# A change to a kernel

A Trainium2 kernel in raw Bass for eight cores. Each change is traced through the code before it is run; then its result is given, and at the end why.

## The inputs

From the reference program:

~~~python
kernel_name = 'mk_prb_d1_jaxref_1024_7b6613'
~~~

The reference program's inputs, by name, type and shape, before any split over the cores:

~~~text
L0_attn_x: float32 [16, 2048, 1024]
L0_attn_wq: float32 [1024, 1024]
L0_attn_wk: float32 [1024, 1024]
L0_attn_wv: float32 [1024, 1024]
L0_attn_wo: float32 [1024, 1024]
L0_attn_pope_bias: float32 [16, 64]
L0_ffn_cn_w1: float32 [1024, 1024]
L0_ffn_cn_b1: float32 [1024]
L0_ffn_cn_w2: float32 [1024, 512]
L0_ffn_cn_b2: float32 [512]
L0_ffn_cn_w3: float32 [512, 256]
L0_ffn_cn_b3: float32 [256]
L0_ffn_cn_w4: float32 [256, 1]
L0_ffn_cn_b4: float32 [1]
L0_ffn_gc_w1: float32 [1024, 512]
L0_ffn_gc_b1: float32 [512]
L0_ffn_gc_w2: float32 [512, 256]
L0_ffn_gc_b2: float32 [256]
L0_ffn_gc_w3: float32 [256, 1]
L0_ffn_gc_b3: float32 [1]
L0_ffn_adaptive_range: float32 [1]
~~~

## The kernel

This version passes the check below. Parts that the changes do not touch are left out, as marked.

~~~python
import numpy as np
import ml_dtypes
import concourse.bass as bass
import concourse.mybir as mybir
from concourse.bass_utils import run_bass_kernel_spmd
F32 = mybir.dt.float32
BF16 = mybir.dt.bfloat16
AF = mybir.ActivationFunctionType
ALU = mybir.AluOpType
AX = mybir.AxisListType
PI = float(np.pi)
S, BATCH, DM, NH = 2048, 2, 1024, 16
D = DM // NH
CK = DM // 128
NP = NH // 2
TB = S // 128
SQC = 1024
QT = 512
NCH = S // QT
VD = D + 2
VW = NP * VD
C_B1, C_B2, C_B3, C_GB1, C_GB2, C_B4, C_GB3, C_AR, C_POPE, N_SM = 0, 8, 12, 14, 18, 20, 21, 22, 23, 31
class Order:
    def __init__(self):
        self.stages = []
        self.uses = {}
        self.counts = {}
        self.index = {}
        self.place = {}
        self.w = 0
    def add(self, kind, *key, bank=None):
        self.counts[kind] = self.counts.get(kind, 0) + 1
        self.index[(kind,) + key] = self.counts[kind]
        if bank:
            self.uses[bank] = self.uses.get(bank, 0) + 1
            self.place[(kind,) + key] = (bank, self.uses[bank])
        self.stages.append((kind, key))
    def wbank(self):
        self.w += 1
        return f"w{self.w % 2}"
    def nth(self, kind, *key):
        return self.index[(kind,) + key]
    def at(self, kind, *key):
        return self.place[(kind,) + key]
def order_of_work():
    o = Order()
    def qk_unit(s, j, w, ch):
        got = [("qk", s, j, w, ch, c) for c in range(CK)]
        got.append(("qexp", s, j, w, ch))
        got.append(("ln1p", s, j, w, ch))
        if ch % 2:
            got.append(("rope", s, j, w, ch // 2))
        return got
    def v_unit(s, half, tb):
        return [("v", s, half, tb, c) for c in range(CK)] + [("vev", s, half, tb)]
    def put(st):
        first = st[0] in ("qk", "v") and st[-1] == 0
        o.add(*st, bank=o.wbank() if first else None)
    def pv(s, n, turns):
        j, i = n // 64, n % 64
        key = (s, j, i // 32, i // 16 % 2, i % 16)
        if i % 16 == 0:
            o.add("pvstart", *key[:4], bank="pv0")
            o.uses["pv1"] = o.uses.get("pv1", 0) + 1
        o.add("pv", *key)
        if i % 16 == 15:
            o.add("evac", *key[:4])
            if key[2]:
                turns.append((s, j, key[3]))
    def attention(s):
        turns = []
        def turn():
            o.add("otr", *turns.pop(0), bank=o.wbank())
        def turn_then_put(st):
            if turns and st[0] in ("qk", "v") and st[-1] == 0:
                turn()
            put(st)
        for j in range(NP):
            fills = []
            if j + 1 < NP:
                for u in range(8):
                    fills += qk_unit(s, j + 1, u // 4, u % 4)
                    if j < 4 and u % 2:
                        fills += v_unit(s, 1, 4 * j + u // 2)
            k = 0
            while k < len(fills):
                if fills[k][0] == "ln1p":
                    tail = [fills.pop(k)]
                    if k < len(fills) and fills[k][0] == "rope":
                        tail.append(fills.pop(k))
                    k = min(k + 2, len(fills))
                    fills[k:k] = tail
                    k += len(tail)
                else:
                    k += 1
            side = {}
            if j == 0:
                side.setdefault(0, []).append(("ld_wv", s, 1))
            if j + 2 < NP:
                side.setdefault(0, []).append(("ld_wqk", s, j + 2))
            if j == 0:
                side.setdefault(0, []).append(("ones1", s))
            if j + 1 < NP:
                for r, i in enumerate((9, 10, 11, 27)):
                    side.setdefault(i, []).append(("ktab", s, j + 1, r))
            if j == 1:
                for c, i in enumerate((12, 15, 29, 31, 45, 47, 60, 62)):
                    side.setdefault(i, []).append(("gcsum", s, c))
            if s == 0 and 2 <= j < 6:
                for b in range(4):
                    tb = 4 * (j - 2) + b
                    side.setdefault(0 + 16 * b, []).append(("ldu", tb, 0))
                    side.setdefault(12 + 16 * b, []).append(("stat", 1, tb))
            if s == 0 and j == 6:
                side.setdefault(10, []).append(("rstd", 1))
            if j == NP - 1:
                side.setdefault(0, []).extend([("ld_w1", s), ("ld_wo", s), ("ld_gw1", s)])
                side.setdefault(40, []).append(("gc1", s))
            mm = [k for k, st in enumerate(fills) if st[0] in ("qk", "v")]
            total, given, pos, held = len(mm), 0, 0, []
            for i in range(64):
                n = j * 64 + i
                o.add("score", s, j, i // 32, i // 16 % 2, i % 16)
                ahead = 0
                while i % 16 == 2 and ahead < 4 and given < total and n > 2:
                    if fills[pos][0] in ("qk", "v"):
                        given += 1
                        ahead += 1
                    turn_then_put(fills[pos])
                    pos += 1
                if n >= 2:
                    pv(s, n - 2, turns)
                for st in side.get(i, ()):
                    if st[0] == "ldu":
                        o.add(*st, bank=f"u{st[1] % 2}")
                    elif st[0] == "gc1":
                        o.add(*st, bank=o.wbank())
                    else:
                        o.add(*st)
                if j == NP - 1 and i % 16 == 6 and turns:
                    turn()
                target = min(total, -(-total * (i + 1) // 60))
                while given < target or (pos < len(fills) and fills[pos][0] not in ("qk", "v")):
                    if fills[pos][0] in ("qk", "v"):
                        given += 1
                    if fills[pos][0] == "rope" and i % 16 in (14, 15, 0):
                        held.append(fills[pos])
                    else:
                        turn_then_put(fills[pos])
                    pos += 1
                while held and i % 16 not in (14, 15, 0):
                    put(held.pop(0))
            for st in held + fills[pos:]:
                put(st)
        for n in (NP * 64 - 2, NP * 64 - 1):
            pv(s, n, turns)
    def lnorm(s, tb):
        o.add("lnorm", s, tb)
        o.add("lntr", s, tb, bank=f"s{tb % 2}")
    for s in range(BATCH):
        o.add("ld_wv", s, 0)
        o.add("ld_wqk", s, 0)
        if s:
            o.add("ld_wqk", s, 1)
        o.add("vones", s)
        if s == 0:
# ... lines 167 to 173 left out
            def value_unit(t):
                if values and values[0] < t:
                    for st in v_unit(s, 0, values.pop(0)):
                        put(st)
                    return True
# ... lines 179 to 237 left out
        def unit(kind, q, ob):
            o.add(kind, s, q, ob, bank=o.wbank())
# ... lines 240 to 253 left out
        def fill(units):
            for kind, *key in units:
                if kind == "wo":
                    tb, h = key
                    while h == 0 and tb - 2 in due:
                        flush()
                    o.add("wo", s, tb, h, bank=f"s{tb % 2}" if h == 0 else None)
                    if h:
                        due.append(tb)
                else:
                    unit(kind, *key)
        def norm(tb):
            if s == 0:
                o.add("lnorm", 1, tb)
                if tb + 1 < TB:
                    o.add("ldu", tb + 1, 1, bank="u0")
        def norm_out(tb):
            if s == 0:
                o.add("lntr", 1, tb, bank=f"s{tb % 2}")
        def wo(tb):
            return [("wo", tb, 0), ("wo", tb, 1)]
        def vu(kind, q, lo=0, hi=CK):
            return [(kind, q, ob) for ob in range(lo, hi)]
# ... lines 277 to 285 left out
            def take(n):
                got, pool[:] = pool[:n], pool[n:]
                return got
# ... lines 289 to 340 left out
def build_program():
    nc = bass.Bass("TRN2", target_bir_lowering=False)
    def inp(name, shape):
        return nc.dram_tensor(name, shape, F32, kind="ExternalInput").ap()
# ... lines 345 to 352 left out
    out_d = nc.dram_tensor("out", [BATCH, S, DM], F32, kind="ExternalOutput").ap()
# ... lines 354 to 359 left out
    A = nc.alloc_sbuf_tensor
# ... lines 361 to 373 left out
    cf = [[A(f"cf{p}_{n}", [128, 4], F32) for n in ("m", "al", "be", "m1", "m2", "s", "br", "nbr", "mr", "k1", "k2")] for p in range(2)]
    regions = {}
    top = 0
    for name, size in (("xn", 32), ("ai", 16), ("v0", 24), ("v1", 24), ("qk", 32), ("tab", 24), ("w", 16), ("pt", 6), ("pvs", 8), ("u", 8), ("ex", 8)):
        regions[name] = top
        top += size * 1024
    base, _ = nc.bump_sbuf(top)
    def R(name, region, at, width, dtype):
        return nc.alloc_sbuf_tensor_at(name, [128, width], dtype, offset=base + regions[region] + at)
    K = 1024
    xn = R("xn", "xn", 0, CK * S, BF16)
    ai = [R(f"ai{j}", "ai" if j < 4 else "v0", (j % 4) * 4 * K, S, BF16) for j in range(NP)]
    V = [R("V0", "v0", 0, TB * VW, BF16), R("V1", "v1", 0, TB * VW, BF16)]
    lx = [R(f"lx{i}", "v1", i * 4 * K, DM, F32) for i in range(6)]
    xt = [R(f"xt{i}", "v1", i * 8 * K, DM, F32) for i in range(2)]
    yt = [R(f"yt{i}", "v1", i * 8 * K + 4 * K, DM, F32) for i in range(2)]
    nw1 = R("nw1", "v1", 16 * K, 4 * DM, BF16)
    qe = [[R(f"qe{p}_{h}", "qk", p * 16 * K + h * 4 * K, S, BF16) for h in range(2)] for p in range(2)]
    ke = [[R(f"ke{p}_{h}", "qk", p * 16 * K + 8 * K + h * 4 * K, S, BF16) for h in range(2)] for p in range(2)]
    gw1 = R("gw1", "qk", 0, CK * 512, F32)
    h1 = [R("h1A", "v0", 16 * K, CK * QT, BF16), R("h1B", "qk", 0, CK * QT, BF16)]
    h2, h3 = R("h2", "qk", 8 * K, 4 * QT, BF16), R("h3", "qk", 12 * K, 2 * QT, BF16)
    tz = R("tz", "qk", 14 * K, QT, F32)
    ut_ = [R("ua", "qk", 16 * K, CK * QT, BF16), R("ub", "pvs", 0, CK * QT, BF16)]
    vt_ = [R("va", "qk", 24 * K, CK * QT, BF16), R("vb", "ex", 0, CK * QT, BF16)]
    mx = [R("mx0", "pt", 4 * K, 2 * QT, BF16), R("mx1", "u", 4 * K, 2 * QT, BF16)]
    alb = R("alb", "u", 6 * K, QT, BF16)
    Tc, Ts = R("Tc", "tab", 0, S, BF16), R("Ts", "tab", 4 * K, S, BF16)
    TcK, TsK = R("TcK", "tab", 8 * K, S, BF16), R("TsK", "tab", 12 * K, S, BF16)
    mag = [R(f"mag{i}", "tab", (16 + 2 * i) * K, 1024, BF16) for i in range(2)]
    etmp = R("etmp", "tab", 20 * K, 1024, F32)
    woT = R("woT", "tab", 0, CK * DM, BF16)
    w2t = R("w2t", "tab", 16 * K, CK * 512, BF16)
    wqk = [R(f"wqk{i}", "w", i * 4 * K, 2 * CK * 128, BF16) for i in range(2)]
    wvt = R("wvt", "w", 8 * K, CK * 512, BF16)
    w1t = R("w1t", "w", 0, CK * DM, BF16)
    pt = [R(f"pt{i}", "pt", i * 2 * K, SQC, BF16) for i in range(3)]
    xnb = [R(f"xnb{i}", "pt", i * 2 * K, DM, BF16) for i in range(2)]
    att = [R(f"att{i}", "pvs", i * 2 * K, SQC, BF16) for i in range(2)]
    rec = [R(f"rec{i}", "pvs", (4 + i) * K, TB // 2, F32) for i in range(2)]
    ut = [R(f"ut{i}", "u", i * 4 * K, DM, F32) for i in range(2)]
    ps_s = [nc.alloc_psum_tensor(f"ps_s{i}", [128, 1024], F32) for i in range(2)]
    ps_pv = [nc.alloc_psum_tensor(f"ps_pv{i}", [128, 512], F32) for i in range(2)]
    ps_w = [nc.alloc_psum_tensor(f"ps_w{i}", [128, 512], F32) for i in range(2)]
    o = order_of_work()
    nth, at = o.nth, o.at
    LAST = TB * 4 * NP
    names = ("tabs_ld ident_ld small_ld wsm_ld wv_ld wqk_ld0 wqk_ld1 w1_ld wo_ld w2_ld gw1_ld "
             "l0_ld l1_ld l2_ld l3_ld l4_ld l5_ld u0_ld u1_ld x0_ld x1_ld out0_st out1_st "
             "w0_full w0_free w1_full w1_free s0_full s0_free s1_full s1_free pv0_full pv0_free pv1_full pv1_free "
             "score_full exp_done pv_done qexp_done ln1p_done rope_done ktab_done ones_done "
             "eps_set ang_done trig_a trig_done bst_done mv_done rln_done rs_done lnorm_done "
             "rcp_done gcsum_done hg_done gtmp_done cA_done cB_done "
             "tz_done cb_done tzt_done ct_done mix_step mix_done mixg_done al_step negw_done coef_step coef_done y_done twist_done").split()
    sem = {n: nc.alloc_semaphore(n) for n in names}
    def pw(bank):
        return ps_w[int(bank[1])]
    def pe_program(pe):
        def free(bank, n):
            if n > 1:
                pe.wait_ge(sem[f"{bank}_free"], n - 1)
        pe.wait_ge(sem["ident_ld"], 16)
        for kind, key in o.stages:
            if kind == "lntr":
# ... lines 438 to 442 left out
                for c in range(CK):
                    mm = pe.transpose(dst[:, c * 128:(c + 1) * 128], xnb[tb % 2][:, c * 128:(c + 1) * 128], ident[:])
                mm.then_inc(sem[f"{bank}_full"], 1)
            elif kind == "v":
                s, half, tb, c = key
                bank, n = at("v", s, half, tb, 0)
                if c == 0:
                    if tb == 0:
                        pe.wait_ge(sem["wv_ld"], 16 * nth("ld_wv", s, half))
                    if half == 0:
                        b, k = at("lntr", s, tb)
                        pe.wait_ge(sem[f"{b}_free"], k)
                    free(bank, n)
                mm = pe.matmul(pw(bank)[:], xn[:, c * S + tb * 128:c * S + (tb + 1) * 128], wvt[:, c * 512:(c + 1) * 512],
                               start=(c == 0), stop=(c == CK - 1))
                if c == CK - 1:
                    mm.then_inc(sem[f"{bank}_full"], 1)
            elif kind == "qk":
                s, j, w, ch, c = key
                bank, n = at("qk", s, j, w, ch, 0)
                if c == 0:
                    pe.wait_ge(sem[f"wqk_ld{j % 2}"], 16 * (s * 4 + j // 2 + 1))
                    if j == 0:
                        for tb in (4 * ch + 2, 4 * ch + 3):
                            b, k = at("lntr", s, tb)
                            pe.wait_ge(sem[f"{b}_free"], k)
                    free(bank, n)
                mm = pe.matmul(pw(bank)[:], wqk[j % 2][:, (w * CK + c) * 128:(w * CK + c + 1) * 128],
                               xn[:, c * S + ch * 512:c * S + (ch + 1) * 512], start=(c == 0), stop=(c == CK - 1))
                if c == CK - 1:
                    mm.then_inc(sem[f"{bank}_full"], 1)
            elif kind == "score":
                s, j, hh, sq, blk = key
                n = nth("score", *key)
                if hh == 0 and blk == 0:
                    pe.wait_ge(sem["rope_done"], max(nth("rope", s, j, 1, 1), nth("rope", s, j, 0, sq)))
# ... lines 479 to 483 left out
                    pe.wait_ge(sem["exp_done"], n - 2)
# ... lines 485 to 488 left out
                mm.then_inc(sem["score_full"], 1)
# ... lines 490 to 492 left out
                pe.wait_ge(sem["exp_done"], n)
                if blk == 0 and hh == 0 and sq == 0 and j % 4 == 0:
                    pe.wait_ge(sem["ones_done"], 2 * s + 1 + j // 4)
# ... lines 496 to 511 left out
                    mm.then_inc(sem["pv_done"], 1)
# ... lines 513 to 582 left out
            elif kind == "f3":
                s, q, it, ob = key
                bank, n = at(kind, *key)
                if ob == 0:
                    for kk in (2, 3):
                        hb, hn = at("f2", s, q, it, kk)
                        pe.wait_ge(sem[f"{hb}_free"], hn)
                free(bank, n)
                for k in range(4):
                    mm = pe.matmul(pw(bank)[:], w3t[:, k * 256 + ob * 128:k * 256 + (ob + 1) * 128], h2[:, k * QT:(k + 1) * QT],
                                   start=(k == 0), stop=(k == 3))
                mm.then_inc(sem[f"{bank}_full"], 1)
            elif kind in ("f4b", "f4t"):
                s, q, it = key
                bank, n = at(kind, *key)
                for kk in range(2):
                    hb, hn = at("f3", s, q, it, kk)
                    pe.wait_ge(sem[f"{hb}_free"], hn)
                free(bank, n)
                if kind == "f4b":
                    for k in range(2):
                        mm = pe.matmul(ps_pv[0][:], w4r[:, k * 128:(k + 1) * 128], h3[:, k * QT:(k + 1) * QT], start=(k == 0), stop=(k == 1))
                else:
                    for b in range(4):
                        for k in range(2):
                            mm = pe.matmul(ps_pv[1][:, b:b + 1], h3[:, k * QT + b * 128:k * QT + (b + 1) * 128], w4r[:, k * 128:k * 128 + 1],
                                           start=(k == 0), stop=(k == 1))
                mm.then_inc(sem[f"{bank}_full"], 1)
            elif kind == "wo":
                s, tb, h = key
                bank, n = at("wo", s, tb, 0)
                if h == 0:
                    if tb == 0:
                        pe.wait_ge(sem["wo_ld"], 16 * (s + 1))
                        for sq in range(2):
                            b, k = at("otr", s, NP - 1, sq)
                            pe.wait_ge(sem[f"{b}_free"], k)
                    free(bank, n)
                for c in range(CK):
                    mm = pe.matmul(ps_s[tb % 2][:, h * 512:(h + 1) * 512], ai[c][:, tb * 128:(tb + 1) * 128],
                                   woT[:, c * DM + h * 512:c * DM + (h + 1) * 512], start=(c == 0), stop=(c == CK - 1))
                if h:
                    mm.then_inc(sem[f"{bank}_full"], 1)
    s_used, v_bank, pv1_off, gone = {}, {}, {}, {"s0": 0, "s1": 0}
    for kind, key in o.stages:
        if (kind,) + key in o.place:
            b, n = at(kind, *key)
            gone[b] = n
            if kind == "v":
                v_bank[key[:3]] = (b, n)
        if kind == "score" and key[1:] == (0, 0, 0, 0):
            s_used[(kind,) + key] = (gone["s0"], gone["s1"])
        if kind == "pvstart" and key[1:] == (0, 0, 0):
            pv1_off[key[0]] = gone.get("pv1", 0) + 1 - gone["pv0"]
    def act_program(act):
        act.wait_ge(sem["ang_done"], 2)
        act.activation(sinb[:], ang[:], AF.Sin, bias=epsc[:, 2:3], scale=1.0)
        act.activation(negb[:], ang[:], AF.Abs, bias=epsc[:, 2:3], scale=1.0).then_inc(sem["trig_a"], 1)
        act.wait_ge(sem["trig_a"], 1)
        act.activation(cosb[:], negb[:], AF.Sin, bias=epsc[:, 1:2], scale=-1.0).then_inc(sem["trig_a"], 1)
        n_rln = 0
        for kind, key in o.stages:
            if kind == "stat" and key[0] == 0 or kind == "rstd":
                if kind == "stat":
                    s, tb = key
                    lo, hi, need = tb, tb + 1, nth("stat", s, tb)
                else:
                    lo, hi, need = TB, 2 * TB, nth("stat", 1, TB - 1)
                act.wait_ge(sem["mv_done"], need)
                act.activation(rs[:, lo:hi], mv[:, 2 * lo + 1:2 * hi:2], AF.Ln, bias=epsc[:, 0:1], scale=1.0).then_inc(sem["rln_done"], 1)
                n_rln += 1
                act.wait_ge(sem["rln_done"], n_rln)
                act.activation(rs[:, lo:hi], rs[:, lo:hi], AF.Exp, bias=0.0, scale=-0.5).then_inc(sem["rs_done"], 1)
            elif kind == "lntr":
                s, tb = key
                bank, n = at(kind, *key)
                act.wait_ge(sem[f"{bank}_full"], n)
                src = ps_s[tb % 2].bitcast(BF16)[:, 0:CK * 128].rearrange("p (c t) -> p c t", c=CK)
                dst = xn[:].rearrange("p (c t) -> p c t", c=CK)[:, :, tb * 128:(tb + 1) * 128]
                act.copy(dst, src).then_inc(sem[f"{bank}_free"], 1)
            elif kind == "vev" and key[1] == 0:
                s, half, tb = key
                bank, n = at("v", s, half, tb, 0)
                act.wait_ge(sem[f"{bank}_full"], n)
                dst = V[0][:, tb * VW:(tb + 1) * VW].rearrange("p (h d) -> p h d", d=VD)[:, :, 0:D]
                act.copy(dst, pw(bank)[:].rearrange("p (h d) -> p h d", d=D)).then_inc(sem[f"{bank}_free"], 1)
            elif kind == "qexp":
                s, j, w, ch = key
                bank, n = at("qk", s, j, w, ch, 0)
                act.wait_ge(sem[f"{bank}_full"], n)
                if nth(kind, *key) > 2:
                    act.wait_ge(sem["ln1p_done"], nth(kind, *key) - 2)
                e = nth(kind, *key) % 2 * 512
                act.activation(etmp[:, e:e + 512], pw(bank)[:], AF.Exp, bias=0.0, scale=1.0).then_inc(sem[f"{bank}_free"], 1)
            elif kind == "ln1p":
                s, j, w, ch = key
                n = nth(kind, *key)
                bank, k = at("qk", s, j, w, ch, 0)
                act.wait_ge(sem[f"{bank}_free"], k)
                half = nth("rope", s, j, w, ch // 2)
                if half > 2:
                    act.wait_ge(sem["rope_done"], half - 2)
                e, to = nth(kind, *key) % 2 * 512, ch % 2 * 512
                act.activation(mag[half % 2][:, to:to + 512], etmp[:, e:e + 512], AF.Ln, bias=1.0, scale=1.0).then_inc(sem["ln1p_done"], 1)
            elif kind == "score":
                s, j, hh, sq, blk = key
                n = nth("score", *key)
                act.wait_ge(sem["score_full"], n)
                if n > 3:
                    pb, pn = (n - 4) // 16, (n - 4) % 16
                    if pn == 15:
                        act.wait_ge(sem["pv1_full"], pv1_uses[pb])
                    else:
                        act.wait_ge(sem["pv_done"], (n - 3) - (n - 3) // 16)
                act.activation(pt[(n - 1) % 3][:], ps_s[blk % 2][:], AF.Exp, bias=-8.0, scale=0.125).then_inc(sem["exp_done"], 1)
            elif kind == "gca":
                (s,) = key
                b, k = at("gc1", s)
                act.wait_ge(sem[f"{b}_free"], k)
                for ob in range(4):
                    g = act.activation(hg1[:, ob:ob + 1], hgp[:, ob:ob + 1], AF.Gelu, bias=sm[:, C_GB1 + ob:C_GB1 + ob + 1], scale=1.0 / S)
                g.then_inc(sem["hg_done"], 1)
            elif kind == "gcb":
                (s,) = key
                act.wait_ge(sem["pv1_full"], at("gc2", s)[1])
                act.activation(hg2[:, 0:1], ps_pv[1][:, 0:1], AF.Gelu, bias=sm[:, C_GB2:C_GB2 + 1], scale=1.0)
                act.activation(hg2[:, 1:2], ps_pv[1][:, 1:2], AF.Gelu, bias=sm[:, C_GB2 + 1:C_GB2 + 2], scale=1.0).then_inc(sem["pv1_free"], 1)
            elif kind == "gcc":
                (s,) = key
                act.wait_ge(sem["pv1_full"], at("gc3", s)[1])
                if s:
                    act.wait_ge(sem["cA_done"], s)
                act.activation(tgf[:], ps_pv[1][:, 0:1], AF.Tanh, bias=gtmp[:, 0:1], scale=0.5).then_inc(sem["pv1_free"], 1)
            elif kind == "u":
                s, q, ob = key
                bank, n = at(kind, *key)
                act.wait_ge(sem[f"{bank}_full"], n)
                act.activation(h1[q % 2][:, ob * QT:(ob + 1) * QT], pw(bank)[:], AF.Gelu, bias=sm[:, C_B1 + ob:C_B1 + ob + 1], scale=1.0)
                act.copy(ut_[q % 2][:, ob * QT:(ob + 1) * QT], pw(bank)[:]).then_inc(sem[f"{bank}_free"], 1)
            elif kind == "mix":
                s, q, it, g = key
# ... lines 724 to 726 left out
                for e in range(2):
                    ob = 2 * g + e
                    act.activation(h1[q % 2][:, ob * QT:(ob + 1) * QT], src[:, e * QT:(e + 1) * QT], AF.Gelu,
                                   bias=sm[:, C_B1 + ob:C_B1 + ob + 1], scale=1.0).then_inc(sem["mixg_done"], 1)
            elif kind in ("f2", "f3"):
                s, q, it, ob = key
                bank, n = at(kind, *key)
                dst, off = {"f2": (h2, C_B2), "f3": (h3, C_B3)}[kind]
                act.wait_ge(sem[f"{bank}_full"], n)
                act.activation(dst[:, ob * QT:(ob + 1) * QT], pw(bank)[:], AF.Gelu, bias=sm[:, off + ob:off + ob + 1], scale=1.0).then_inc(sem[f"{bank}_free"], 1)
            elif kind == "f4b":
                s, q, it = key
                bank, n = at(kind, *key)
                act.wait_ge(sem["pv0_full"], n)
                if nth(kind, *key) > 1:
                    act.wait_ge(sem["cb_done"], nth(kind, *key) - 1)
                act.activation(tz[:], ps_pv[0][:], AF.Tanh, bias=gtmp2[:], scale=0.5).then_inc(sem["pv0_free"], 1)
            elif kind == "f4t":
                s, q, it = key
                bank, n = at(kind, *key)
                act.wait_ge(sem["pv1_full"], n)
                if nth(kind, *key) > 2:
                    act.wait_ge(sem["ct_done"], nth(kind, *key) - 2)
                act.activation(tzt[q % 2][:], ps_pv[1][:, 0:4], AF.Tanh, bias=gtmp2[:], scale=0.5).then_inc(sem["pv1_free"], 1)
            elif kind == "fin1":
                s, tb = key
# ... lines 753 to 764 left out
    for kind, key in o.stages:
# ... lines 766 to 768 left out
    for kind, key in o.stages:
        if kind == "mix":
            mix_steps[key] = nth(kind, *key)
    def prev_chunk(s, q):
        return (s, q - 1) if q else (s - 1, NCH - 1)
    def dve_program(v):
# ... lines 775 to 785 left out
        for kind, key in o.stages:
# ... lines 787 to 792 left out
            elif kind == "ktab":
# ... lines 794 to 797 left out
                if r == 0:
                    if j == 0:
                        v.wait_ge(sem["tabs_ld"], 32 * (s + 1))
                    else:
                        v.wait_ge(sem["rope_done"], max(nth("rope", s, j - 1, w, 1) for w in range(2)))
                    v.tensor_scalar(TcK[:], Ts[:], msinb[:, j:j + 1], None, ALU.mult).then_inc(sem["ktab_done"], 1)
                elif r == 1:
                    v.tensor_scalar(TsK[:], Tc[:], sinb[:, j:j + 1], None, ALU.mult).then_inc(sem["ktab_done"], 1)
                elif r == 2:
                    v.wait_ge(sem["ktab_done"], n - 2)
                    v.scalar_tensor_tensor(TcK[:], Tc[:], cosb[:, j:j + 1], TcK[:], ALU.mult, ALU.add).then_inc(sem["ktab_done"], 1)
                else:
                    v.wait_ge(sem["ktab_done"], n - 2)
                    v.scalar_tensor_tensor(TsK[:], Ts[:], cosb[:, j:j + 1], TsK[:], ALU.mult, ALU.add).then_inc(sem["ktab_done"], 1)
            elif kind == "stat":
                s, tb = key
# ... lines 814 to 819 left out
                v.bn_stats(bst[n % 2][:, 0:6], src[:, 0:512])
                v.bn_stats(bst[n % 2][:, 6:12], src[:, 512:1024]).then_inc(sem["bst_done"], 1)
                v.wait_ge(sem["bst_done"], n)
                v.bn_aggr(mv[:, 2 * (s * TB + tb):2 * (s * TB + tb) + 2], bst[n % 2][:]).then_inc(sem["mv_done"], 1)
            elif kind == "lnorm":
# ... lines 825 to 832 left out
                    v.wait_ge(sem[f"{b}_ld"], 16 * c)
                if n > 2:
                    ps, ptb = divmod(n - 3, TB)
                    b, c = at("lntr", ps, ptb)
                    v.wait_ge(sem[f"{b}_full"], c)
                v.tensor_scalar(xnb[tb % 2][:], src[:], mv[:, 2 * k:2 * k + 1], rs[:, k:k + 1], ALU.subtract, ALU.mult).then_inc(sem["lnorm_done"], 1)
            elif kind == "vev" and key[1] == 1:
                s, half, tb = key
                bank, n = at("v", s, half, tb, 0)
                v.wait_ge(sem[f"{bank}_full"], n)
                dst = V[half][:, tb * VW:(tb + 1) * VW].rearrange("p (h d) -> p h d", d=VD)[:, :, 0:D]
                v.tensor_copy(dst, pw(bank)[:].rearrange("p (h d) -> p h d", d=D)).then_inc(sem[f"{bank}_free"], 1)
            elif kind == "rope":
                s, j, w, half = key
                n = nth(kind, *key)
                v.wait_ge(sem["ln1p_done"], nth("ln1p", s, j, w, 2 * half + 1))
                if w:
                    v.wait_ge(sem["ktab_done"], nth("ktab", s, j, 3))
                cs_, sn_ = (TcK, TsK) if w else (Tc, Ts)
                dst = (ke if w else qe)[j % 2]
                c0 = half * 1024
                for hh in range(2):
                    lo = hh * 64
                    v.tensor_mul(dst[hh][0:64, c0:c0 + 1024], mag[n % 2][lo:lo + 64, :], cs_[lo:lo + 64, c0:c0 + 1024])
                    op = v.tensor_mul(dst[hh][64:128, c0:c0 + 1024], mag[n % 2][lo:lo + 64, :], sn_[lo:lo + 64, c0:c0 + 1024])
                op.then_inc(sem["rope_done"], 1)
            elif kind == "evac":
                s, j, hh, sq = key
                n = nth(kind, *key)
                _, use = at("pvstart", *key)
                use = (use, use + pv1_off[s])
                for m in range(2):
                    v.wait_ge(sem[f"pv{m}_full"], use[m])
                    v.reciprocal(rec[n % 2][:, 4 * m:4 * m + 4], ps_pv[m][:, D:4 * (D + 1):D + 1]).then_inc(sem["rcp_done"], 1)
                if hh == 0 and (s, j) != (0, 0):
                    b, k = at("otr", *((s, j - 1) if j else (s - 1, NP - 1)), sq)
                    v.wait_ge(sem[f"{b}_full"], k)
                for m in range(2):
                    v.wait_ge(sem["rcp_done"], 2 * n - 1 + m)
                    r_ = rec[n % 2][:, 4 * m:4 * m + 4].unsqueeze(2).broadcast_to([128, 4, D])
                    dst = att[sq][:, m * 512:(m + 1) * 512].rearrange("p (t c) -> p t c", t=4)[:, :, hh * D:(hh + 1) * D]
                    src = ps_pv[m][:, 0:4 * (D + 1)].rearrange("p (t d) -> p t d", t=4)[:, :, 0:D]
                    v.tensor_mul(dst, src, r_).then_inc(sem[f"pv{m}_free"], 1)
            elif kind == "otr":
                s, j, sq = key
                bank, n = at(kind, *key)
                v.wait_ge(sem[f"{bank}_full"], n)
                v.tensor_copy(ai[j][:, sq * SQC:(sq + 1) * SQC], pw(bank).bitcast(BF16)[:]).then_inc(sem[f"{bank}_free"], 1)
            elif kind == "gcsum":
                s, c = key
                for tb in (TB - 2, TB - 1):
                    b, k = at("lntr", s, tb)
                    v.wait_ge(sem[f"{b}_free"], k)
                v.reduce_sum(gcv[:, c:c + 1], xn[:, c * S:(c + 1) * S], axis=AX.X).then_inc(sem["gcsum_done"], 1)
            elif kind == "gc1":
                (s,) = key
                bank, n = at(kind, *key)
                v.wait_ge(sem[f"{bank}_full"], n)
                v.tensor_copy(hgp[:], pw(bank)[:, 0:4]).then_inc(sem[f"{bank}_free"], 1)
            elif kind == "gcc":
                (s,) = key
# ... lines 894 to 930 left out
                    def step(op):
                        op.then_inc(sem["coef_step"], 1)
# ... lines 933 to 1006 left out
            elif kind == "fin2":
# ... lines 1008 to 1010 left out
                v.wait_ge(sem["twist_done"], nth("fin1", s, tb))
                v.wait_ge(sem[f"{bank}_full"], k)
                v.tensor_add(yt[i][:], ps_s[tb % 2][:], yt[i][:]).then_inc(sem[f"{bank}_free"], 1)
    def pool_program(pool):
        for kind, key in o.stages:
            if kind == "ld_wv":
                s, half = key
                if half:
                    b, n = at("v", s, 0, TB - 1, 0)
                    pool.wait_ge(sem[f"{b}_full"], n)
                elif s:
                    b, n = at("vv", s - 1, NCH - 1, CK - 1)
                    pool.wait_ge(sem[f"{b}_full"], n)
                else:
                    pool.wait_ge(sem["l0_ld"], 16)
                pool.dma_start(wvt[:], wv_d[half]).then_inc(sem["wv_ld"], 16)
            elif kind == "ld_wqk":
                s, j = key
                if j >= 2:
                    for w in range(2):
                        b, n = at("qk", s, j - 2, w, NCH - 1, 0)
                        pool.wait_ge(sem[f"{b}_full"], n)
                elif s:
                    b, n = at("vv", s - 1, NCH - 1, CK - 1)
                    pool.wait_ge(sem[f"{b}_full"], n)
                else:
                    pool.wait_ge(sem["lnorm_done"], 14 if j else 1)
                pool.dma_start(wqk[j % 2][:], wqk_d[j]).then_inc(sem[f"wqk_ld{j % 2}"], 16)
            elif kind == "vones":
                (s,) = key
                if s:
                    b, n = at("wo", s - 1, TB - 1, 0)
                    pool.wait_ge(sem[f"{b}_full"], n)
                pool.memset(V[0][:].rearrange("p (b d) -> p b d", d=VD)[:, :, D:D + 1], 1.0).then_inc(sem["ones_done"], 1)
            elif kind == "ld_small":
                pool.wait_ge(sem["lnorm_done"], TB)
                pool.dma_start(w3t[:], w3_d).then_inc(sem["wsm_ld"], 16)
                pool.dma_start(gw2t[:], g2_d).then_inc(sem["wsm_ld"], 16)
                pool.dma_start(w4r[:], w4_d).then_inc(sem["wsm_ld"], 16)
                pool.dma_start(gw3r[:], g3_d).then_inc(sem["wsm_ld"], 16)
            elif kind == "ones1":
                (s,) = key
                if s == 0:
                    pool.wait_ge(sem["lnorm_done"], TB)
                else:
                    for i in range(2):
                        pool.wait_ge(sem[f"out{i}_st"], 16 * at("ldx", s - 1, TB - 2 + i)[1])
                pool.memset(V[1][:].rearrange("p (b d) -> p b d", d=VD)[:, :, D:D + 1], 1.0).then_inc(sem["ones_done"], 1)
            elif kind == "ld_w1":
                (s,) = key
                b, n = at("qk", s, NP - 1, 1, NCH - 1, 0)
                pool.wait_ge(sem[f"{b}_full"], n)
                pool.dma_start(w1t[:], w1_d).then_inc(sem["w1_ld"], 16)
            elif kind == "ld_wo":
                (s,) = key
                pool.wait_ge(sem["rope_done"], nth("rope", s, NP - 1, 1, 1))
                pool.dma_start(w2t[:], w2_d).then_inc(sem["w2_ld"], 16)
                pool.dma_start(woT[:], wo_d).then_inc(sem["wo_ld"], 16)
    def sp_program(sp):
        for kind, key in o.stages:
            if kind == "ldx0":
                (tb,) = key
                b, n = at(kind, *key)
                if n > 1:
                    sp.wait_ge(sem["lnorm_done"], tb - 5)
                if tb == 1:
                    sp.dma_start(sm[:], sm_d).then_inc(sem["small_ld"], 16)
                    sp.dma_start(ident[:], ident_d).then_inc(sem["ident_ld"], 16)
                sp.dma_start(lx[tb % 6][:], x_d[0, tb * 128:(tb + 1) * 128, :]).then_inc(sem[f"{b}_ld"], 16)
            elif kind == "ld_tabs":
                (s,) = key
                if s:
                    b, n = at("wo", s - 1, TB - 1, 0)
                    sp.wait_ge(sem[f"{b}_full"], n)
                sp.dma_start(Tc[:], tc_d).then_inc(sem["tabs_ld"], 16)
                sp.dma_start(Ts[:], ts_d).then_inc(sem["tabs_ld"], 16)
            elif kind == "ldu":
                tb, again = key
                b, n = at(kind, *key)
                if again:
                    if tb:
                        sp.wait_ge(sem["lnorm_done"], nth("lnorm", 1, tb - 1))
                    else:
                        sp.wait_ge(sem["mv_done"], nth("stat", 1, TB - 1))
                elif tb >= 2:
                    sp.wait_ge(sem["mv_done"], nth("stat", 1, tb - 2))
                sp.dma_start(ut[0 if again else tb % 2][:], x_d[1, tb * 128:(tb + 1) * 128, :]).then_inc(sem[f"{b}_ld"], 16)
            elif kind == "ld_gw1":
                (s,) = key
                sp.wait_ge(sem["score_full"], nth("score", s, NP - 2, 1, 1, TB - 1))
                sp.dma_start(gw1[:], g1_d).then_inc(sem["gw1_ld"], 16)
            elif kind == "ldx":
                s, tb = key
                b, n = at(kind, *key)
                if tb < 2:
                    sp.wait_ge(sem["pv1_full"], pv1_uses[4 * NP * (s + 1) - 1])
                else:
                    sp.wait_ge(sem["twist_done"], nth("fin1", s, tb - 2))
                sp.dma_start(xt[tb % 2][:], x_d[s, tb * 128:(tb + 1) * 128, :]).then_inc(sem[f"{b}_ld"], 16)
            elif kind == "store":
                s, tb = key
                b, n = at("wo", s, tb, 0)
                sp.wait_ge(sem[f"{b}_free"], n)
                sp.dma_start(out_d[s, tb * 128:(tb + 1) * 128, :], yt[tb % 2][:]).then_inc(sem[f"out{tb % 2}_st"], 16)
        for i in range(2):
            sp.wait_ge(sem[f"out{i}_st"], 16 * o.uses[f"x{i}"])
# ... lines 1117 to 1123 left out
_NC_CACHE = {}
def _get_nc(S, BATCH):
    key = (S, BATCH)
    if key not in _NC_CACHE:
        _NC_CACHE[key] = build_program()
    return _NC_CACHE[key]
# ... lines 1130 to 1134 left out
    B_total, S, DM = x.shape
# ... lines 1136 to 1138 left out
    def f32(a):
        return np.ascontiguousarray(np.asarray(a, np.float32))
    def rows(w):
        w = f32(w)
        return f32(w.reshape(w.shape[0] // 128, 128, w.shape[1]).transpose(1, 0, 2).reshape(128, -1))
    def cols(b):
        return f32(b).reshape(-1, 128).T
# ... lines 1146 to 1173 left out
~~~

## The check

Each version is built for the chip and then run in the instruction-level simulator with its race detector on. The run must end, and the outputs must be finite and agree with the reference within bounds. A version can fail by a data race, a semaphore race, a deadlock, NaN or inf, wrong values, a read of memory that it has not written, or a refusal by the build. The simulator fills memory that was never written with NaN and refuses most reads of bytes that still belong to an earlier tile. The race detector takes semaphore waits and drains, with what follows from them, as order. Queue order serves between TensorE's matmuls and transposes, except in the row-tile case below; on another engine it does not order a compute instruction's write after an earlier compute instruction's read, whatever the distance. It also counts as data races, when nothing orders them, two engines on one PSUM bank and 32-partition quadrant, reads included; two matmuls from different row tiles of one tiling mode into one bank and quadrant; and two Pool instructions in which different Q7 cores both read or both write the same 16 partitions, the cores being counted from each operand's start partition. A wait on an engine's compute instruction covers its earlier compute instructions. Most reads of SBUF or PSUM bytes last written under another tensor's name are refused, padding included.

## Change 1, to the kernel above

~~~diff
--- before.py
+++ after.py
@@ -51,6 +51,8 @@
         if ch % 2:
             got.append(("rope", s, j, w, ch // 2))
         return got
+    def raw_unit(s, j, w, ch):
+        return [("qk", s, j, w, ch, c) for c in range(CK)] + [("qcp", s, j, w, ch)]
     def v_unit(s, half, tb):
         return [("v", s, half, tb, c) for c in range(CK)] + [("vev", s, half, tb)]
     def put(st):
@@ -75,24 +77,23 @@
             if turns and st[0] in ("qk", "v") and st[-1] == 0:
                 turn()
             put(st)
+        later = []
+        def soft(st, n):
+            if st[0] == "qcp":
+                _, s, j, w, ch = st
+                if ch == NCH - 1 or w == 0 and ch % 2:
+                    part = ch // 2 if w == 0 else 0
+                    later.append((n + 1, ("sexp", s, j, w, part)))
+                    later.append((n + 2, ("sln", s, j, w, part)))
+                    for half in (range(2) if w else (part,)):
+                        later.append((n + 5 + 3 * half * w, ("rope", s, j, w, half)))
         for j in range(NP):
             fills = []
             if j + 1 < NP:
                 for u in range(8):
-                    fills += qk_unit(s, j + 1, u // 4, u % 4)
+                    fills += raw_unit(s, j + 1, 1 - u // 4, u % 4)
                     if j < 4 and u % 2:
                         fills += v_unit(s, 1, 4 * j + u // 2)
-            k = 0
-            while k < len(fills):
-                if fills[k][0] == "ln1p":
-                    tail = [fills.pop(k)]
-                    if k < len(fills) and fills[k][0] == "rope":
-                        tail.append(fills.pop(k))
-                    k = min(k + 2, len(fills))
-                    fills[k:k] = tail
-                    k += len(tail)
-                else:
-                    k += 1
             side = {}
             if j == 0:
                 side.setdefault(0, []).append(("ld_wv", s, 1))
@@ -117,7 +118,7 @@
                 side.setdefault(0, []).extend([("ld_w1", s), ("ld_wo", s), ("ld_gw1", s)])
                 side.setdefault(40, []).append(("gc1", s))
             mm = [k for k, st in enumerate(fills) if st[0] in ("qk", "v")]
-            total, given, pos, held = len(mm), 0, 0, []
+            total, given, pos = len(mm), 0, 0
             for i in range(64):
                 n = j * 64 + i
                 o.add("score", s, j, i // 32, i // 16 % 2, i % 16)
@@ -127,6 +128,7 @@
                         given += 1
                         ahead += 1
                     turn_then_put(fills[pos])
+                    soft(fills[pos], n)
                     pos += 1
                 if n >= 2:
                     pv(s, n - 2, turns)
@@ -139,19 +141,17 @@
                         o.add(*st)
                 if j == NP - 1 and i % 16 == 6 and turns:
                     turn()
+                for st in [st for t, st in later if t <= n and (st[0] != "rope" or 1 <= i % 16 < 14)]:
+                    o.add(*st)
+                    later[:] = [e for e in later if e[1] != st]
                 target = min(total, -(-total * (i + 1) // 60))
                 while given < target or (pos < len(fills) and fills[pos][0] not in ("qk", "v")):
                     if fills[pos][0] in ("qk", "v"):
                         given += 1
-                    if fills[pos][0] == "rope" and i % 16 in (14, 15, 0):
-                        held.append(fills[pos])
-                    else:
-                        turn_then_put(fills[pos])
+                    turn_then_put(fills[pos])
+                    soft(fills[pos], n)
                     pos += 1
-                while held and i % 16 not in (14, 15, 0):
-                    put(held.pop(0))
-            for st in held + fills[pos:]:
-                put(st)
+            assert pos == len(fills)
         for n in (NP * 64 - 2, NP * 64 - 1):
             pv(s, n, turns)
     def lnorm(s, tb):
@@ -383,7 +383,7 @@
     K = 1024
     xn = R("xn", "xn", 0, CK * S, BF16)
     ai = [R(f"ai{j}", "ai" if j < 4 else "v0", (j % 4) * 4 * K, S, BF16) for j in range(NP)]
-    V = [R("V0", "v0", 0, TB * VW, BF16), R("V1", "v1", 0, TB * VW, BF16)]
+    V = [R("V0", "v0", 0, TB * VW, BF16), R("V1", "v1", 24 * K - 2 * TB * VW, TB * VW, BF16)]
     lx = [R(f"lx{i}", "v1", i * 4 * K, DM, F32) for i in range(6)]
     xt = [R(f"xt{i}", "v1", i * 8 * K, DM, F32) for i in range(2)]
     yt = [R(f"yt{i}", "v1", i * 8 * K + 4 * K, DM, F32) for i in range(2)]
@@ -398,9 +398,10 @@
     vt_ = [R("va", "qk", 24 * K, CK * QT, BF16), R("vb", "ex", 0, CK * QT, BF16)]
     mx = [R("mx0", "pt", 4 * K, 2 * QT, BF16), R("mx1", "u", 4 * K, 2 * QT, BF16)]
     alb = R("alb", "u", 6 * K, QT, BF16)
+    raw = [R("rawq", "ex", 0, S, F32), R("rawk", "v0", 2 * TB * VW, S, F32)]
     Tc, Ts = R("Tc", "tab", 0, S, BF16), R("Ts", "tab", 4 * K, S, BF16)
     TcK, TsK = R("TcK", "tab", 8 * K, S, BF16), R("TsK", "tab", 12 * K, S, BF16)
-    mag = [R(f"mag{i}", "tab", (16 + 2 * i) * K, 1024, BF16) for i in range(2)]
+    mag = R("mag", "tab", 16 * K, S, BF16)
     etmp = R("etmp", "tab", 20 * K, 1024, F32)
     woT = R("woT", "tab", 0, CK * DM, BF16)
     w2t = R("w2t", "tab", 16 * K, CK * 512, BF16)
@@ -421,7 +422,7 @@
     names = ("tabs_ld ident_ld small_ld wsm_ld wv_ld wqk_ld0 wqk_ld1 w1_ld wo_ld w2_ld gw1_ld "
              "l0_ld l1_ld l2_ld l3_ld l4_ld l5_ld u0_ld u1_ld x0_ld x1_ld out0_st out1_st "
              "w0_full w0_free w1_full w1_free s0_full s0_free s1_full s1_free pv0_full pv0_free pv1_full pv1_free "
-             "score_full exp_done pv_done qexp_done ln1p_done rope_done ktab_done ones_done "
+             "sexp_done sln_done score_full exp_done pv_done qexp_done ln1p_done rope_done ktab_done ones_done "
              "eps_set ang_done trig_a trig_done bst_done mv_done rln_done rs_done lnorm_done "
              "rcp_done gcsum_done hg_done gtmp_done cA_done cB_done "
              "tz_done cb_done tzt_done ct_done mix_step mix_done mixg_done al_step negw_done coef_step coef_done y_done twist_done").split()
@@ -634,6 +635,10 @@
             s_used[(kind,) + key] = (gone["s0"], gone["s1"])
         if kind == "pvstart" and key[1:] == (0, 0, 0):
             pv1_off[key[0]] = gone.get("pv1", 0) + 1 - gone["pv0"]
+    def read_before(s, j, w, part):
+        if w == 0:
+            return [(s, j, 1, part)]
+        return [(s, j - 1, u, h) for u in range(2) for h in range(2)]
     def act_program(act):
         act.wait_ge(sem["ang_done"], 2)
         act.activation(sinb[:], ang[:], AF.Sin, bias=epsc[:, 2:3], scale=1.0)
@@ -680,10 +685,11 @@
                 bank, k = at("qk", s, j, w, ch, 0)
                 act.wait_ge(sem[f"{bank}_free"], k)
                 half = nth("rope", s, j, w, ch // 2)
-                if half > 2:
-                    act.wait_ge(sem["rope_done"], half - 2)
+                before = max(half - 2, min(nth("rope", s, 0, w, 0) for w in range(2)) - 1)
+                if before:
+                    act.wait_ge(sem["rope_done"], before)
                 e, to = nth(kind, *key) % 2 * 512, ch % 2 * 512
-                act.activation(mag[half % 2][:, to:to + 512], etmp[:, e:e + 512], AF.Ln, bias=1.0, scale=1.0).then_inc(sem["ln1p_done"], 1)
+                act.activation(mag[:, half % 2 * 1024 + to:half % 2 * 1024 + to + 512], etmp[:, e:e + 512], AF.Ln, bias=1.0, scale=1.0).then_inc(sem["ln1p_done"], 1)
             elif kind == "score":
                 s, j, hh, sq, blk = key
                 n = nth("score", *key)
@@ -695,6 +701,19 @@
                     else:
                         act.wait_ge(sem["pv_done"], (n - 3) - (n - 3) // 16)
                 act.activation(pt[(n - 1) % 3][:], ps_s[blk % 2][:], AF.Exp, bias=-8.0, scale=0.125).then_inc(sem["exp_done"], 1)
+            elif kind == "sexp":
+                s, j, w, part = key
+                c0, c1 = (0, S) if w else (part * 1024, part * 1024 + 1024)
+                for ch in range(c0 // 512, c1 // 512):
+                    b, k = at("qk", s, j, w, ch, 0)
+                    act.wait_ge(sem[f"{b}_free"], k)
+                act.activation(raw[w][:, c0:c1], raw[w][:, c0:c1], AF.Exp, bias=0.0, scale=1.0).then_inc(sem["sexp_done"], 1)
+            elif kind == "sln":
+                s, j, w, part = key
+                c0, c1 = (0, S) if w else (part * 1024, part * 1024 + 1024)
+                act.wait_ge(sem["sexp_done"], nth("sexp", *key))
+                act.wait_ge(sem["rope_done"], max(nth("rope", *r) for r in read_before(s, j, w, part)))
+                act.activation(mag[:, c0:c1], raw[w][:, c0:c1], AF.Ln, bias=1.0, scale=1.0).then_inc(sem["sln_done"], 1)
             elif kind == "gca":
                 (s,) = key
                 b, k = at("gc1", s)
@@ -842,19 +861,30 @@
                 v.wait_ge(sem[f"{bank}_full"], n)
                 dst = V[half][:, tb * VW:(tb + 1) * VW].rearrange("p (h d) -> p h d", d=VD)[:, :, 0:D]
                 v.tensor_copy(dst, pw(bank)[:].rearrange("p (h d) -> p h d", d=D)).then_inc(sem[f"{bank}_free"], 1)
+            elif kind == "qcp":
+                s, j, w, ch = key
+                bank, n = at("qk", s, j, w, ch, 0)
+                v.wait_ge(sem[f"{bank}_full"], n)
+                if j > 1 or s and j:
+                    v.wait_ge(sem["sln_done"], nth("sln", *((s, j - 1) if j > 1 else (s - 1, NP - 1)), w, 0 if w else ch // 2))
+                v.tensor_copy(raw[w][:, ch * 512:(ch + 1) * 512], pw(bank)[:]).then_inc(sem[f"{bank}_free"], 1)
             elif kind == "rope":
                 s, j, w, half = key
                 n = nth(kind, *key)
-                v.wait_ge(sem["ln1p_done"], nth("ln1p", s, j, w, 2 * half + 1))
+                if j:
+                    v.wait_ge(sem["sln_done"], nth("sln", s, j, w, 0 if w else half))
+                else:
+                    v.wait_ge(sem["ln1p_done"], nth("ln1p", s, j, w, 2 * half + 1))
                 if w:
                     v.wait_ge(sem["ktab_done"], nth("ktab", s, j, 3))
                 cs_, sn_ = (TcK, TsK) if w else (Tc, Ts)
                 dst = (ke if w else qe)[j % 2]
                 c0 = half * 1024
+                m0 = (half if j else n % 2) * 1024
                 for hh in range(2):
                     lo = hh * 64
-                    v.tensor_mul(dst[hh][0:64, c0:c0 + 1024], mag[n % 2][lo:lo + 64, :], cs_[lo:lo + 64, c0:c0 + 1024])
-                    op = v.tensor_mul(dst[hh][64:128, c0:c0 + 1024], mag[n % 2][lo:lo + 64, :], sn_[lo:lo + 64, c0:c0 + 1024])
+                    v.tensor_mul(dst[hh][0:64, c0:c0 + 1024], mag[lo:lo + 64, m0:m0 + 1024], cs_[lo:lo + 64, c0:c0 + 1024])
+                    op = v.tensor_mul(dst[hh][64:128, c0:c0 + 1024], mag[lo:lo + 64, m0:m0 + 1024], sn_[lo:lo + 64, c0:c0 + 1024])
                 op.then_inc(sem["rope_done"], 1)
             elif kind == "evac":
                 s, j, hh, sq = key
@@ -1058,12 +1088,13 @@
                 pool.memset(V[1][:].rearrange("p (b d) -> p b d", d=VD)[:, :, D:D + 1], 1.0).then_inc(sem["ones_done"], 1)
             elif kind == "ld_w1":
                 (s,) = key
-                b, n = at("qk", s, NP - 1, 1, NCH - 1, 0)
-                pool.wait_ge(sem[f"{b}_full"], n)
+                for w in range(2):
+                    b, n = at("qk", s, NP - 1, w, NCH - 1, 0)
+                    pool.wait_ge(sem[f"{b}_full"], n)
                 pool.dma_start(w1t[:], w1_d).then_inc(sem["w1_ld"], 16)
             elif kind == "ld_wo":
                 (s,) = key
-                pool.wait_ge(sem["rope_done"], nth("rope", s, NP - 1, 1, 1))
+                pool.wait_ge(sem["rope_done"], nth("rope", s, NP - 1, 0, 1))
                 pool.dma_start(w2t[:], w2_d).then_inc(sem["w2_ld"], 16)
                 pool.dma_start(woT[:], wo_d).then_inc(sem["wo_ld"], 16)
     def sp_program(sp):
~~~

### Trace

1. Hunks in diff order.
 - `raw_unit` is added: eight `qk` stages and a `qcp`.
 - `soft` fills `later` with `sexp`, `sln` and `rope`; fills now run w=1 first; the ln1p shuffle and `held` go.
 - `later` is drained once per i.
 - `V1` moves inside region v1; `rawq` goes in ex; `rawk` starts in v0; `mag` becomes one [128, 2048] tensor.
 - `sexp_done` and `sln_done` are added.
 - `read_before`, the `ln1p` wait and index, the ACT `sexp`/`sln`, the DVE `qcp` and the `rope` are new or changed.
 - `ld_w1` waits on both w; `ld_wo` waits on rope (7,0,1).
 - Left out in part: act_program, the MLP order, and the writers and readers of `nw1`, `xt`, `yt` and `vt_`.

2. Addresses. TB*VW = 16*528 = 8448 elements, 16896 bytes. V0 is v0+0..16896. `rawk` is S*4 = 8192 bytes at v0+16896, ending at 25088. Since v0 is 24576 bytes, the last 512 bytes are v1+0..512. V1 starts at 24576-16896 = 7680 and ends at v1+24576, so it misses `rawk`. `rawq` fills ex exactly, 8192. `mag` is 4096 bytes at tab+16K, and `etmp` begins at 20K. ai4..ai7 end at v0+16384. During attention no two live tensors here overlap.

3. Does `rawk` hit `lx0` while it is read? Only at s=0, where the last user is lnorm tb=12. The qk matmul waits on `lntr` frees, those need `lnorm_done`, and qcp waits on PE's `{bank}_full`. V1 now also covers all of `lx5`; `ones1` waits `lnorm_done` TB, and `vev` follows PE matmuls behind `wv_ld` 2, hence behind v(0,0,15). Both are ordered.

4. V1 against `nw1` (v1+16384..24576). The old V1 shared 16384..16896: the end of block 15, heads 12 to 15. The last pv of j=7 already read those bytes, so the old writer of nw1's first 512 bytes had to follow the last pv. Later parts of the same fill inherit that if it ascends; the fill is not printed. In s=1, `vev` writes follow a PE full, which covers PE's earlier nw1 reads. For `yt`, the old V1 already covered yt0 and yt1 whole; the same DVE copies and the same memset now cover part of that. The exact line that orders the last store before `vev` is not traced here, but the new layout adds no yt byte. This is a small open risk.

5. `rawk` against h1A (v0+16K..24K). ACT `u` writes h1A after ACT `sln` read rawk, and queue order does not cover that. The `u` waits w_full, PE's u follows the j=7 scores, those wait `rope_done`, and each rope waits `sln_done`. Closed by that chain. In s=1, qcp waits a PE full issued after all f2 reads of h1A. `rawq` against `vb` follows the same pattern through PE. The xt0 tail: `ldx` tb<2 waits the last pv1_full; in the other direction DVE `fin2` waits `twist_done`.

6. Schedule for j<4, with total 96. Target is ceil(1.6(i+1)). The k projection ends at 40 matmuls, i=24; sexp 25, sln 26, rope half 0 at 29, half 1 due at 32, but 32%16 = 0 delays it to 33. ktab r=3 is at 27, before 29. q part 0 ends at 64 matmuls, i=39: sexp 40, sln 41, rope 44. Part 1 ends at 88, i=54: sexp 55, sln 56, rope 59. The four extra matmuls at 2 (not for j=0), 18, 34 and 50 do not move these (84 are given at i=50).

7. Schedule for j=4..6, with total 64. k ends at 32, i=29: sexp 30, sln 31, ropes at 34 and 37. q part 0 ends at i=44: sexp 45, sln 46, rope 49. Part 1 ends at i=59: sexp 60, sln 61, rope due at 64, which is i=0 of the next j, so it is emitted at i=1. Does a score come first? Score (hh 0, sq 0) waits only ropes (1,1) and (0,0); sq=1 starts at i=16 and waits (0,1). The late rope writes qe columns 1024..2047, which sq=0 does not read. For j=7 this is also the last rope, so `ld_wo` waits the right one for Tc, Ts and mag before woT and w2t land. Pool waits there on a stage one step later, and nothing in that rope needs Pool. At i>=59 target equals total, so the assert holds.

8. `ktab` r=0 at i=9 waits `rope_done` for both w, half 1, of the current j. The last of those is at i=1, so DVE does not wait on its own future. No cycle.

9. `mag` reuse. sln(j,1) writes all columns after `read_before` names all four ropes of j-1; the latest is i=1, against sln at 26 or 31. sln(j,0,part) waits rope (j,1,part), 34 or 37 against 46 or 61. For j=0 in s=1, `before` = max(half-2, 33-1) is at least 32 and covers all of batch 0; for s=0 it starts at 0, then half-2. The rope reads m0 = n%2 for j=0, matching ln1p, and `half` for later j, matching sln's c0. All read bytes were written under `mag`.

10. `raw` reuse. qcp(j,w,ch) waits sln(j-1,w,part), or sln(0,7,...) for s=1, j=1; s=0, j=1 is the first use. sexp waits each chunk's `{b}_free`, which qcp increments; sln waits its own `sexp_done`. k needs chunks 0..3 and each q part needs its two. At `mag`, the sln write and rope read are joined by `sln_done` with matching counts, since both programs walk `o.stages`.

11. PSUM. The w bank use moves from an ACT reader to a DVE reader; PE waits n-1 frees before use n, so increments from two engines on one w_free stay serial. Each ps_w tile is one 2 KiB bank, and the Trainium skill's PSUM page makes concurrent access by bank the hazard; only the reader touches it. An fp32 copy from PSUM to SBUF is legal on DVE.

12. The removed `qexp`/`ln1p` for j>=1 took `etmp` waits with them; only j=0 uses `etmp` now, with its own counts. Late ropes overwrite ke/qe of j-2 parity: DVE has waited w_full of a qk issued after those scores. `ld_w1` now waits both w, needed because w=0 ends last.

13. Weighing: no certain fault was found. The riskiest new access is `rawk`'s sharing with h1A and lx0, the first closed by the rope waiting `sln_done` and the score waiting `rope_done`. Next is the late rope (7,0,1) before woT, closed by the changed `ld_wo` wait. What remains is the unprinted nw1 fill over V1. The forecast is a pass.

Verdict before the run: it passes the check (chance of passing: 80 in 100).

### Result

The version passed the check. It also gave the right result on a Trainium2 chip.

## Why change 1 passed

A near version read memory that it had not written, or went out of bounds:

~~~text
RuntimeError: Attempt to read data for sbuf tensor mag0_92 (id: 111) accessed memory that's potentially conflicting with
  - magw_94 (line 382, 
~~~

From that version to this one:

~~~diff
--- before.py
+++ after.py
@@ -402,6 +402,5 @@
     Tc, Ts = R("Tc", "tab", 0, S, BF16), R("Ts", "tab", 4 * K, S, BF16)
     TcK, TsK = R("TcK", "tab", 8 * K, S, BF16), R("TsK", "tab", 12 * K, S, BF16)
-    mag = [R(f"mag{i}", "tab", (16 + 2 * i) * K, 1024, BF16) for i in range(2)]
-    magw = R("magw", "tab", 16 * K, S, BF16)
+    mag = R("mag", "tab", 16 * K, S, BF16)
     etmp = R("etmp", "tab", 20 * K, 1024, F32)
     woT = R("woT", "tab", 0, CK * DM, BF16)
@@ -691,5 +690,5 @@
                     act.wait_ge(sem["rope_done"], before)
                 e, to = nth(kind, *key) % 2 * 512, ch % 2 * 512
-                act.activation(mag[half % 2][:, to:to + 512], etmp[:, e:e + 512], AF.Ln, bias=1.0, scale=1.0).then_inc(sem["ln1p_done"], 1)
+                act.activation(mag[:, half % 2 * 1024 + to:half % 2 * 1024 + to + 512], etmp[:, e:e + 512], AF.Ln, bias=1.0, scale=1.0).then_inc(sem["ln1p_done"], 1)
             elif kind == "score":
                 s, j, hh, sq, blk = key
@@ -715,5 +714,5 @@
                 act.wait_ge(sem["sexp_done"], nth("sexp", *key))
                 act.wait_ge(sem["rope_done"], max(nth("rope", *r) for r in read_before(s, j, w, part)))
-                act.activation(magw[:, c0:c1], raw[w][:, c0:c1], AF.Ln, bias=1.0, scale=1.0).then_inc(sem["sln_done"], 1)
+                act.activation(mag[:, c0:c1], raw[w][:, c0:c1], AF.Ln, bias=1.0, scale=1.0).then_inc(sem["sln_done"], 1)
             elif kind == "gca":
                 (s,) = key
@@ -882,9 +881,9 @@
                 dst = (ke if w else qe)[j % 2]
                 c0 = half * 1024
-                src = mag[half] if j else mag[n % 2]
+                m0 = (half if j else n % 2) * 1024
                 for hh in range(2):
                     lo = hh * 64
-                    v.tensor_mul(dst[hh][0:64, c0:c0 + 1024], src[lo:lo + 64, :], cs_[lo:lo + 64, c0:c0 + 1024])
-                    op = v.tensor_mul(dst[hh][64:128, c0:c0 + 1024], src[lo:lo + 64, :], sn_[lo:lo + 64, c0:c0 + 1024])
+                    v.tensor_mul(dst[hh][0:64, c0:c0 + 1024], mag[lo:lo + 64, m0:m0 + 1024], cs_[lo:lo + 64, c0:c0 + 1024])
+                    op = v.tensor_mul(dst[hh][64:128, c0:c0 + 1024], mag[lo:lo + 64, m0:m0 + 1024], sn_[lo:lo + 64, c0:c0 + 1024])
                 op.then_inc(sem["rope_done"], 1)
             elif kind == "evac":
~~~

The place easiest to break is the `mag` buffer, which now has two kinds of writer. `ln1p` fills it in 512-column pieces for j=0. `sln` fills 1024 columns for q, or all 2048 for k, when j is 1 or more. The rope reads either 1024-column half.

One allocation keeps this right: `mag = R("mag", "tab", 16 * K, S, BF16)`. Both writers and the rope's `mag[lo:lo + 64, m0:m0 + 1024]` use that name. The check decides the case: it refuses most reads of bytes last written under another tensor's name.

The near version kept `mag0` and `mag1` at 16K and 18K of tab and laid `magw` over both. Its `sln` wrote `magw`, while its rope read `src = mag[half] if j else mag[n % 2]`. The message names `mag0_92` as the tensor read and `magw_94` as the conflict; the first such read is likely the rope of j=1, w=1, half 0. The kernel before the change was protected because `ln1p` and the rope both used the `mag0`/`mag1` names.

Order over the shared bytes holds too. `sln` waits `rope_done` for every rope in `read_before`, each rope of j≥1 waits its own `sln_done`, and in batch 1 `before` is at least 33-1 = 32, all the ropes of batch 0.

The trace in hindsight. The forecast was right. Step 9 decided it: it matched `m0` with the columns each writer fills and noted that the bytes read "were written under `mag`", the property the near version lacked. Step 13 ranked `rawk` as riskier; the near run shows the `mag` naming did break one edit away.

The recounts agree: `rawk` ends 512 bytes into v1, `V1` starts at 7680, and the last q rope of j=4..6 falls due at 64 and is emitted at i=1 of the next j.

Step 4 rested on the unprinted `nw1` fill and on a `yt` order that it did not trace. The pass settles those doubts for the simulator's check.

To carry over. When a buffer gains a second writer of a different width, check that every reader reaches those bytes through the tensor name under which they were last written, because this check refuses most reads of bytes last written under another tensor's name even when the semaphores order them.
